# A change to a kernel

A Trainium2 kernel in raw Bass. Each change is traced through the code before it is run; then its result is given, and at the end why.

## The inputs

From the reference program:

~~~python
kernel_name = 'mk_gnn_preln_d2_gnn_r8_45eb65'
~~~

The reference program's inputs, by name, type and shape:

~~~text
x: float32 [12500, 64]
src: int32 [200000]
dst: int32 [200000]
edge_attr_64: float32 [200000, 64]
L0_gnn_W1l: float32 [64, 64]
L0_gnn_W1r: float32 [64, 64]
L0_gnn_b1: float32 [64]
L0_gnn_W2l: float32 [64, 64]
L0_gnn_W2r: float32 [64, 64]
L0_gnn_b2: float32 [64]
L1_gnn_W1: float32 [192, 64]
L1_gnn_b1: float32 [64]
L1_gnn_W2: float32 [64, 64]
L1_gnn_b2: float32 [64]
~~~

## The kernel

This version passes the check below. Parts that the changes do not touch are left out, as marked.

~~~python
from contextlib import ExitStack
import concourse.bass as bass
from concourse import mybir
P = 128
N = 12500
E = 200000
D = 64
D1 = D + 1
BT = 30
BE = BT * P
NB = -(-E // BE)
FULL = E // BE
REST = E - FULL * BE
REST_P = REST // BT
REST_T = REST - REST_P * BT
W = P
# ... lines 17 to 20 left out
GW = 7
GROUPS = WINDOWS // GW
SW = 2 * W
SW_SHIFT = 8
SRC_WINDOWS = -(-N // SW)
GU = 7
NG = SRC_WINDOWS // GU
# ... lines 28 to 31 left out
FETCHED = 2
RB = 2
ET = 6
ES = BT // ET
LAG = 2
CH = 8
ZC = 1264
PT = 10
PIECES = BT // PT
# ... lines 41 to 43 left out
PARTS = 3
# ... lines 45 to 49 left out
AX = mybir.AxisListType.X
# ... lines 51 to 53 left out
U32 = mybir.dt.uint32
# ... lines 55 to 57 left out
class Own:
    def __init__(self, nc, own, name):
        self.nc, self.own, self.name, self.all = nc, own, name, []
    def tmp(self, s, shape, dt=F32):
        return self.own.enter_context(self.nc.sbuf_tensor(f"{self.name}_{s}", shape, dt))
    def psum(self, s, shape, dt=F32):
        return self.own.enter_context(self.nc.psum_tensor(f"{self.name}_{s}", shape, dt))
    def sem(self, s):
        self.all.append(self.own.enter_context(self.nc.semaphore(f"{self.name}_{s}")))
        return self.all[-1]
    def clear(self):
        for sem in self.all:
            self.nc.gpsimd.sem_clear(sem)
    def sems(self, *names):
        return [self.sem(s) for s in names]
def several(n, make, s, *a):
    return [make(f"{s}{h}", *a) for h in range(n)]
def pair(make, s, *a):
    return several(2, make, s, *a)
def wait_alone(eng, sem, value):
    if not isinstance(value, int):
        value = eng.to_reg(value)
    eng.wait_ge(sem, 1)
    eng.wait_ge(sem, value)
def link(eng, ins, sem, value):
    ins.then_inc(sem, 1)
    eng.wait_ge(sem, value)
MANY = 1 << 20
# ... lines 86 to 103 left out
def norm_vector(dve, k, s, part_ready, between=None):
    n = WINDOWS // s.parts
    for i in range(s.parts):
# ... lines 107 to 109 left out
        dve.scalar_tensor_tensor(k.centred[:, part, :], wide(s.sum[:, part], 2, [P, n, D]), -1.0 / D, k.x[:, part, :],
                                 ALU.mult, ALU.add).then_inc(s.centred, 1)
    if between is not None:
        between()
    for i in range(s.parts):
        part = slice(i * n, (i + 1) * n)
        dve.wait_ge(s.squared, i + 1)
        last = dve.tensor_reduce(s.var[:, part], s.square[:, part, :], AX, ALU.add)
    link(dve, last, s.step, s.parts + 1)
    dve.tensor_scalar(s.var[:], s.var[:], 1.0 / D, EPS, ALU.mult, ALU.add).then_inc(s.var_ready, 1)
# ... lines 120 to 123 left out
    link(dve, dve.tensor_scalar(s.fix[:], s.fix[:], -0.5, 1.5, ALU.mult, ALU.add), s.step, s.parts + 5)
# ... lines 125 to 134 left out
class Norm:
    def __init__(self, k, o):
        self.parts = 7
        self.square = k.own
        self.sum, self.var, self.root, self.rough, self.fix = (o.tmp(t, [P, WINDOWS]) for t in ("sum", "var", "root", "rough", "fix"))
        self.step, self.centred, self.squared, self.var_ready, self.root_ready = o.sems("step", "centred", "squared", "var_ready", "root_ready")
def constants(nc, ctx, k):
    def sb(name, shape, dt=F32):
# ... lines 143 to 148 stand in the diff
    k.iota = sb("iota", [P, SW])
    k.iota_b, k.nodes_b = sb("iota_b", [P, P], BF16), sb("nodes_b", [P, SW], BF16)
    k.later_tile = sb("later_tile", [P, 2 * BT], BF16)
    k.part_no = sb("part_no", [P, 1])
    k.node_of = sb("node_of", [P, 2])
    k.spare_row = sb("spare_row", [P, BT])
    k.conv_w = [sb(f"conv{i}_w", [D, 2 * D]) for i in (1, 2)]
    k.conv_b = [sb(f"conv{i}_b", [P, D]) for i in (1, 2)]
# ... lines 157 to 163 left out
    k.first_row = sb("first_row", [P, NG, FETCHED])
    k.place = sb("place", [P, NB, BT], U16)
    k.slot_src = sb("slot_src", [P, NB, SRC_WINDOWS], BF16)
# ... lines 167 to 172 left out
    k.parts_table = dram("parts_table", [ROWS, PARTS * D], BF16)
    k.ids = dram("ids", [2, NB, BE], I32)
    k.b_table = dram("b_table", [ROWS + SW, PARTS * D], BF16)
    k.slot_rows = dram("slot_rows", [NB, SLOTS], BF16)
# ... lines 177 to 179 left out
def setup(nc, k, io):
    with ExitStack() as own:
# ... lines 182 to 199 left out
        x_landed = several(len(pieces), o.sem, "x_landed")
        ids_landed, ids_stored = ([o.sem(f"{s}_{what}") for s in ("src", "dst")] for what in ("landed", "stored"))
        cleared, ids_cleared, x_cleared, masks, w_landed, dst_float, src_float, relative, ids_turned, ids_kept = o.sems(
            "cleared", "ids_cleared", "x_cleared", "masks", "w_landed", "dst_float", "src_float", "relative", "ids_turned", "ids_kept")
        blocks_made, blocks_stored, offset_landed, row_landed, zeros_stored, w_turned, step, d_rows_made, d_rows_stored = o.sems(
# ... lines 205 to 209 left out
        def _(sp):
            def load_ids(name, to, landed):
                sp.dma_start(to[0:FULL], io[name][0:FULL * BE].rearrange("(q e) -> q e", e=BE)).then_inc(landed, 16)
                sp.dma_start(to[FULL:NB, 0:REST], io[name][FULL * BE:E].rearrange("(q e) -> q e", q=1)).then_inc(landed, 16)
# ... lines 214 to 231 left out
            sp.dma_start(offset_i[:], k.blocks[2:3, :].to_broadcast([P, NB])).then_inc(offset_landed, 16)
# ... lines 233 to 239 left out
        def _(act):
# ... lines 241 to 245 left out
            for to, name in ((k.conv_b[0], "L0_gnn_b1"), (k.conv_b[1], "L0_gnn_b2"), (k.edge_b1, "L1_gnn_b1")):
                act.dma_start(to[:], io[name].rearrange("(a d) -> a d", a=1).to_broadcast([P, D])).then_inc(w_landed, 16)
# ... lines 248 to 252 left out
            act.dma_start(windows_of_rows(k.b_table[ROWS:ROWS + SW, :]), zeros[:]).then_inc(zeros_stored, 16)
# ... lines 254 to 282 left out
        def _(pe):
            pe.wait_ge(masks, 3)
            pe.wait_ge(w_landed, 16 * 13)
            for i in range(4):
                mm = pe.transpose(w_ps[:, i, :], w_rows[:, i, :], k.ident[0:D, 0:D])
            mm.then_inc(w_turned, 1)
            for g in range(2 * half):
# ... lines 290 to 296 left out
                for t in range(t0, t1):
                    mm = pe.transpose(ids_ps[g % 2][:, t - t0, :], ids_f[1 - g // half].rearrange("q (p t) -> q t p", t=BT)[:, t, :],
# ... lines 299 to 344 left out
def project(nc, k, name, depth, weights, feed, relu, table, keep, steps=False, out=None, resident=False):
    with ExitStack() as own:
# ... lines 347 to 350 left out
        if not resident:
            rows = pair(o.tmp, "rows", [P, GW, PARTS, D], BF16) if split else pair(o.tmp, "rows", [P, GW, D])
        left = pair(o.tmp, "left", [P, GW, D]) if split else (None, None)
        turn_ps, rows_ps = pair(o.psum, "turn_ps", [P, GW + 1, P]), pair(o.psum, "rows_ps", [P, GW + 1, P])
# ... lines 355 to 361 left out
        last = GROUPS - 1
# ... lines 363 to 399 left out
        def _(pe):
            def turn(g, h, used, n):
# ... lines 402 to 404 left out
                for i in range(GW):
                    mm = pe.transpose(turn_ps[h][0:depth, i, :], stage[h][:, i, :], k.ident[:])
                mm.then_inc(turned, 1)
            def products(g, h, used, n):
# ... lines 409 to 411 left out
                for i in range(GW):
                    mm = pe.matmul(rows_ps[h][:, i, 0:cols], h_t[h][:, i, :], weights[:], start=True, stop=True)
# ... lines 414 to 455 left out
class Sorting:
# ... lines 457 to 464 left out
        self.hot = o.tmp("slot_hot", [P, BT, P], BF16)
# ... lines 466 to 471 left out
        self.rank_taken, self.rank_kept, self.rank_spread, self.hot_made, self.scattered, self.slots_taken, self.row_turned, self.row_made = o.sems(
            "rank_taken", "rank_kept", "rank_spread", "slot_hot_made", "scattered", "slots_taken", "row_turned", "row_made")
# ... lines 474 to 484 left out
    def plane(self, dve, c, h, n, i):
        shape = [P, BT, SRC_COLS // QUAD, QUAD]
        if i == 0:
            if n >= 1:
                dve.wait_ge(self.scattered, c)
            dve.wait_ge(self.member_made, c + 1)
        made = dve.tensor_tensor(self.planes[:, :, i, :].rearrange("p t (n q) -> p t n q", q=QUAD), self.member[:].rearrange("p t (n q) -> p t n q", q=QUAD),
                                 wide(self.number[h][:, 1 + i], 2, shape), ALU.mult)
        if i:
            made.then_inc(self.planes_made, 1)
    def count(self, pe, c, n):
# ... lines 496 to 498 left out
        for t in range(BT):
            mm = pe.matmul(self.count_ps[0:BT, 0:SRC_WINDOWS], self.k.later_tile[:, BT - 1 - t:2 * BT - 1 - t], self.member[:, t, 0:SRC_WINDOWS],
                           start=(t == 0), stop=(t == BT - 1))
        mm.then_inc(self.counted, 1)
    def keep_earlier(self, act, c, n):
        act.wait_ge(self.counted, c + 1)
        if n >= 1:
            act.wait_ge(self.ranked, PIECES * c)
        act.copy(self.earlier[:], self.count_ps[0:BT, 0:SRC_WINDOWS]).then_inc(self.earlier_kept, 1)
    def prefix(self, pe, c, n, j):
        tiles = range(j * PT, (j + 1) * PT)
        if j == 0:
            pe.wait_ge(self.earlier_kept, c + 1)
            if n == 0:
                pe.wait_ge(self.tables_made, 1)
        if n >= 1 or j:
            pe.wait_ge(self.ranks_kept, PIECES * c + j)
        to = self.rank_ps[:, 0:PT * SRC_WINDOWS].rearrange("p (t w) -> p t w", w=SRC_WINDOWS)
        pe.matmul(to, self.k.before_b[:], self.member[:, j * PT:(j + 1) * PT, 0:SRC_WINDOWS], start=True, stop=False, skip_group_check=True)
        for t in tiles:
            mm = pe.matmul(to[:, t - j * PT, :], self.tile_rows[:, t, :], self.earlier[:], start=False, stop=(t == tiles[-1]), skip_group_check=True)
        mm.then_inc(self.ranked, 1)
    def keep_ranks(self, act, c, n, j):
        act.wait_ge(self.ranked, PIECES * c + j + 1)
        if n >= 1 and j == 0:
            act.wait_ge(self.rank_taken, c)
        act.copy(self.ranks[:, j * PT:(j + 1) * PT, :].rearrange("p t w -> p (t w)"), self.rank_ps[:, 0:PT * SRC_WINDOWS]).then_inc(self.ranks_kept, 1)
    def choose(self, dve, c, n):
        dve.wait_ge(self.ranks_kept, PIECES * c + PIECES)
        dve.tensor_tensor(self.ranks[:], self.ranks[:], self.member[:, :, 0:SRC_WINDOWS], ALU.mult).then_inc(self.chosen_made, 1)
    def sum_chosen(self, dve, c, n):
# ... lines 530 to 532 left out
        dve.tensor_reduce(self.rank[:], self.ranks[:], AX, ALU.add).then_inc(self.rank_taken, 1)
    def keep_rank(self, act, c):
        wait_alone(act, self.rank_taken, c + 1)
        act.copy(self.rank_of[:, bass.ds(c, 1), :].rearrange("p c t -> p (c t)"), self.rank[:]).then_inc(self.rank_kept, 1)
    def spread_rank(self, dve, c):
        dve.wait_ge(self.rank_taken, c + 1)
        dve.tensor_copy(self.rank_quads[:], wide(self.rank[:], 2, [P, BT, QUAD])).then_inc(self.rank_spread, 1)
    def slots(self, dve, c, n, j):
        if j == 0:
            if n >= 1:
                dve.wait_ge(self.scattered, c)
            dve.wait_ge(self.rank_spread, c + 1)
        shape = [P, PT, P // QUAD, QUAD]
        dve.tensor_tensor(self.hot[:, j * PT:(j + 1) * PT, :].rearrange("p t (n q) -> p t n q", q=QUAD), wide(quads(self.k.iota_b[:]), 1, shape),
                          wide(self.rank_quads[:, j * PT:(j + 1) * PT, :], 2, shape), ALU.is_equal).then_inc(self.hot_made, 1)
    def scatter(self, pe, c, n, j):
        if j == 0:
            pe.wait_ge(self.planes_made, c + 1)
            if n >= 1:
                pe.wait_ge(self.slots_taken, c)
        pe.wait_ge(self.hot_made, PIECES * c + j + 1)
        to = self.slot_ps[:, 0:2 * SRC_WINDOWS].rearrange("p (i w) -> p i w", i=2)
        for t in range(j * PT, (j + 1) * PT):
            mm = pe.matmul(to, self.hot[:, t, :], self.planes[:, t, :, 0:SRC_WINDOWS], start=(t == 0), stop=(t == BT - 1))
        if j == PIECES - 1:
            mm.then_inc(self.scattered, 1)
    def turn(self, pe, c, n):
        wait_alone(pe, self.slots_taken, c + 1)
# ... lines 561 to 563 left out
    def take_slots(self, act, c, n):
# ... lines 565 to 570 left out
        act.copy(k.slot_dst[:, bass.ds(c, 1), :].rearrange("p c w -> p (c w)"), self.slot_ps[:, SRC_WINDOWS:2 * SRC_WINDOWS]).then_inc(self.slots_taken, 1)
    def take_row(self, act, c, n):
# ... lines 573 to 575 left out
        act.copy(self.row[:], self.row_ps[0:SRC_WINDOWS, 0:P]).then_inc(self.row_made, 1)
    def store_row(self, sp, c):
        sp.wait_ge(self.row_made, c + 1)
        sp.dma_start(self.k.slot_rows[bass.ds(c, 1), :].rearrange("c (w p) -> (c w) p", p=P), self.row[:]).then_inc(self.row_stored, 16)
    def put_places(self, dve):
# ... lines 581 to 585 left out
        for i, part in enumerate((slice(0, n), slice(n, NB))):
            m = part.stop - part.start
            link(dve, dve.scalar_tensor_tensor(place[:, 0:m], self.rank_of[:, part], float(SRC_WINDOWS), k.src_window[:, part], ALU.mult, ALU.add), self.step, 4 * i + 1)
            link(dve, dve.tensor_scalar(no_slot[:, 0:m], place[:, 0:m], float(SLOTS), float(1 << 18), ALU.is_ge, ALU.mult), self.step, 4 * i + 2)
            link(dve, dve.tensor_tensor(place[:, 0:m], place[:, 0:m], no_slot[:, 0:m], ALU.add), self.step, 4 * i + 3)
            link(dve, dve.tensor_tensor(k.place[:, part], place[:, 0:m], wide(k.spare_row[:], 1, [P, m, BT]), ALU.min), self.step, 4 * i + 4)
    def count_missed(self, dve):
# ... lines 593 to 595 left out
        link(dve, dve.tensor_reduce(self.missed[:], flags, AX, ALU.add), self.step, 10)
        dve.wait_ge(self.missed_summed, 1)
        dve.tensor_scalar(self.k.extra[:], self.rank_ps[0:1, 0:1], float(NB * BE - E), None, ALU.subtract)
    def sum_missed(self, pe):
        pe.wait_ge(self.ranks_kept, PIECES * NB)
        pe.wait_ge(self.step, 10)
        pe.matmul(self.rank_ps[0:1, 0:1], self.missed[:], self.k.iota[:, 1:2], start=True, stop=True).then_inc(self.missed_summed, 1)
def conv(nc, k, name, sorting):
# ... lines 604 to 616 stand in the diff
        zero = None if sorting else o.tmp("zero", [P, ZC])
# ... lines 618 to 628 stand in the diff
        begun, hot_t_made, hot_d_made, expanded, copied, reduced, summed, dst_ready, moved, added = o.sems(
            "begun", "hot_t_made", "hot_d_made", "expanded", "copied", "reduced", "summed", "dst_ready", "moved", "added")
        own.callback(o.clear)
        block = own.enter_context(nc.Block())
        ahead = 2 if sorting else 0
        def in_turn(eng, first, second):
            for b in range(-ahead, 1):
                first(b, b % 2, b)
# ... lines 637 to 643 left out
            with eng.Fori(1, pairs) as i:
# ... lines 645 to 651 left out
        def sorts(b, lag):
            return sorting and (not isinstance(b, int) or 0 <= b + lag < NB)
        @block.sync
        def _(sp):
            def load(b, n):
                if sorting:
                    s.store_row(sp, b)
                    sp.wait_ge(s.row_stored, 16 * (b + 1))
                for g in range(NG):
# ... lines 661 to 667 stand in the diff
                to = k.sorted.rearrange("(p r) d -> p (r d)", p=P)
                for i in range(RB * RING_ROWS * D // P // ZC):
                    sp.dma_start(to[:, i * ZC:(i + 1) * ZC], zero[:]).then_inc(zeros_stored, 16)
            with sp.Fori(1, NB) as b:
                load(b, MANY)
            if not sorting:
                sp.wait_ge(zeros_stored, 16 * (RB * RING_ROWS * D // P // ZC))
        @block.gpsimd
        def _(pool):
            pool.memset(k.acc[:], 0.0).then_inc(begun, 1)
            if sorting:
# ... lines 679 to 698 stand in the diff
            def expand(b, h, n, i):
                g, (u0, u1) = i // ns, steps[i // ns][i % ns]
                if i % ns == 0:
                    pe.wait_ge(hot_t_made, NG * b + g + 1)
                if n >= 1 or i >= 2:
                    pe.wait_ge(copied, bs * b + i - 1)
# ... lines 705 to 711 stand in the diff
                g, (u0, u1) = i // ns, steps[i // ns][i % ns]
                if i % ns == 0:
                    pe.wait_ge(hot_d_made, NG * b + g + 1)
                if i == 0 and n >= 2:
                    pe.wait_ge(summed, b - 1)
# ... lines 717 to 723 stand in the diff
                                       start=(i == 0 and u == 0 and v == 0), stop=(i == bs - 1 and u == GU - 1), skip_group_check=True)
                if i % ns == ns - 1:
                    mm.then_inc(reduced, 1)
            def move(b, n):
                pe.wait_ge(summed, b + 1)
                if n >= 1:
                    pe.wait_ge(added, b)
                to = [moved_ps[:, v * cols:(v + 2) * cols] for v in range(2)]
                of = block_sum[:, :, 0:cols]
                pe.matmul(to[0].rearrange("p (v d) -> p v d", v=2), moved_to[:, 0:P], of, start=True, stop=False, skip_group_check=True)
                pe.matmul(to[1].rearrange("p (v d) -> p v d", v=2), moved_to[:, P:SW], of, start=False, stop=True, skip_group_check=True).then_inc(moved, 1)
            def first(b, h, n):
                if n >= 0:
                    for i in range(cut):
                        expand(b, h, n, i)
                        if i < 2 and n >= 1:
# ... lines 740 to 758 stand in the diff
                c, m = b + 2, n if n == MANY else n + 2
                for i in range(cut, bs):
                    if n >= 0:
                        expand(b, h, n, i)
# ... lines 763 to 772 stand in the diff
                reduce(NB - 1, (NB - 1) % 2, MANY, i)
            move(NB - 1, MANY)
            if sorting:
                s.sum_missed(pe)
# ... lines 777 to 786 stand in the diff
                if n >= 2:
                    wait_alone(act, hot_d_made, NG * b - NG)
                act.copy(dst_of[h][:], wide(k.slot_dst[:, bass.ds(b, 1), :].rearrange("p b w -> p (b w)"), 2, [P, SRC_WINDOWS, QUAD])).then_inc(dst_ready, 1)
                if not sorting:
                    if n == 0:
# ... lines 792 to 808 stand in the diff
                        take_dst(b + 1, 1 - h, n if n == MANY else n + 1)
            def second(b, h, n):
# ... lines 811 to 820 stand in the diff
            if sorting:
                s.spread_numbers(act, 0, 0, 0)
# ... lines 823 to 829 stand in the diff
                number = NG * b + g
                hot, n_cols = (h + g) % 2, (GU - fetched[g]) * P
                dve.wait_ge(landed[g], 16 * (b + 1))
# ... lines 833 to 839 stand in the diff
                if n >= 1 or g >= 2:
                    dve.wait_ge(reduced, number - 1)
                same_number(dve, hot_d[hot], k.nodes_b[:] if sorting else nodes_ps[:, 0:SW // 2].bitcast(BF16), dst_of[h], g).then_inc(hot_d_made, 1)
            def take(b, h, n):
                dve.wait_ge(reduced, NG * b + NG)
                dve.tensor_scalar(moved_to[:], k.iota[:], k.shift_to[:, bass.ds(b, 1)], None, ALU.is_equal)
                both = sums[h][:, 0:2 * wide_cols].rearrange("p (v d) -> p v d", v=2)
                if sorting:
                    dve.tensor_copy(block_sum[:, :, D:D1], both[:, :, PARTS * D:])
                dve.tensor_reduce(block_sum[:, :, 0:D], both[:, :, 0:PARTS * D].rearrange("p v (i d) -> p v d i", i=PARTS), AX, ALU.add).then_inc(summed, 1)
            def add(b, n):
                at = dve.value_load(k.block_row[0:1, bass.ds(b, 1)], min_val=0, max_val=WINDOWS - 1)
                dve.wait_ge(moved, b + 1)
                if n >= 1:
                    dve.wait_ge(added, b)
                part = k.acc[:, bass.ds(at, 3), 0:cols]
                dve.tensor_tensor(part, part, moved_ps[:, 0:3 * cols].rearrange("p (v d) -> p v d", v=3), ALU.add).then_inc(added, 1)
            def first(b, h, n):
# ... lines 858 to 893 stand in the diff
                link(dve, dve.tensor_copy(nodes_ps[:, 0:SW // 2], k.nodes_b[:].bitcast(F32)), nodes_kept, 1)
                units = k.slot_src[:].rearrange("p b (g u) -> p b g u", u=GU)[:, :, :, GU - FETCHED:GU]
                dve.tensor_tensor(row_of[:], units, wide(k.first_row[:], 1, [P, NB, NG, FETCHED]), ALU.add).then_inc(rows_numbered, 1)
                make_hot(0, 0, 0, 0)
            in_turn(dve, first, second)
            take(NB - 1, (NB - 1) % 2, MANY)
            add(NB - 1, MANY)
            if sorting:
                s.count_missed(dve)
def sum_edges(nc, k, edge_attr):
    with ExitStack() as own:
        o = Own(nc, own, "edge")
        acc, sub = k.acc, ET * D
        attr, dst_row, rows = (several(ES, o.tmp, s, shape, dt) for s, shape, dt in (("attr", [P, sub], F32), ("dst_row", [P, ET * P], BF16), ("rows", [P, ET, D], F32)))
        attr_t, hot_b = pair(o.tmp, "attr_t", [P, ET // 2, P]), pair(o.tmp, "hot_b", [P, 2, ET * P], BF16)
        b_win, index = pair(o.tmp, "b_win", [P, 2, PARTS * D], BF16), pair(o.tmp, "index", [P, BT], U32)
        edges, slot_row = several(NG, o.tmp, "edges", [P, GU, D]), several(NG, o.tmp, "slot_row", [P, GU * P], BF16)
        hot_t, hot = pair(o.tmp, "hot_t", [P, 2, GU * P], BF16), pair(o.tmp, "hot", [P, GU, SW], BF16)
        left = pair(o.tmp, "left", [P, GW, D])
        parts = pair(o.tmp, "parts", [P, GU, PARTS, D1], BF16)
        src_of = pair(o.tmp, "src_of", [P, SRC_WINDOWS, QUAD], BF16)
        attr_ps, rows_ps, nodes_ps = o.psum("attr_ps", [P, 4, P]), pair(o.psum, "rows_ps", [P, CH, D]), o.psum("nodes_ps", [P, 512])
        a_ps, sums = pair(o.psum, "a_ps", [P, CH, D]), pair(o.psum, "sums", [P, 512])
        attr_landed, dst_landed, scattered = (several(ES, o.sem, s) for s in ("attr_landed", "dst_landed", "scattered"))
        edges_landed, row_landed = several(NG, o.sem, "edges_landed"), several(NG, o.sem, "row_landed")
        b_landed = pair(o.sem, "b_landed")
        turned, attr_ready, hot_b_made, product, rows_ready, index_made = o.sems("turned", "attr_ready", "hot_b_made", "product", "rows_ready", "index_made")
        split, a_first, a_second, src_ready, rest_landed, nodes_kept = o.sems("split", "a_first", "a_second", "src_ready", "rest_landed", "nodes_kept")
        hot_t_made, expanded, totaled, first_made, left_made, second_made, third_made, summed, added = o.sems(
# ... lines 923 to 961 left out
        def _(sp):
            last = edge_attr[FULL * BE:FULL * BE + REST_P * BT, :].rearrange("(p t) d -> p (t d)", t=BT)
            rest = edge_attr[FULL * BE + REST_P * BT:E, :].rearrange("(p t) d -> p (t d)", p=1)
            def load(b, h, n, j):
                if n >= 1:
                    sp.wait_ge(turned, ES * (b - 1) + j + 1)
                if isinstance(b, int) and b == NB - 1:
# ... lines 969 to 972 left out
                    sp.dma_start(attr[j][0:REST_P, :], last[:, j * sub:(j + 1) * sub]).then_inc(attr_landed[j], 16)
                else:
                    sp.dma_start(attr[j][:], edge_attr[0:FULL * BE, :].rearrange("(p t) d -> p (t d)", t=BT)[bass.ds(b * P, P), j * sub:(j + 1) * sub]).then_inc(attr_landed[j], 16)
                if j == 0:
# ... lines 977 to 979 left out
                    sp.dma_start(b_win[h][:], windows_of_rows(k.b_table[bass.ds(least, SW), :])).then_inc(b_landed[h], 16)
                if n >= 1:
                    sp.wait_ge(hot_b_made, ES * (b - 1) + j + 1)
                sp.dma_start(dst_row[j][:], k.dst_rows[bass.ds(b, 1), j * ET * P:(j + 1) * ET * P].to_broadcast([P, ET * P])).then_inc(dst_landed[j], 16)
            def take(b, h, n, j):
# ... lines 985 to 989 left out
                sp.dma_start(slot_row[j][:], k.slot_rows[bass.ds(at, 1), j * GU * P:(j + 1) * GU * P].to_broadcast([P, GU * P])).then_inc(row_landed[j], 16)
                sp.wait_ge(totaled, NG * at + j + 1)
                sp.dma_start(edges[j][:], k.sorted[h * RING_ROWS:h * RING_ROWS + SLOTS, :].rearrange("(i w) d -> i w d", w=SRC_WINDOWS)[:, j * GU:(j + 1) * GU, :]).then_inc(edges_landed[j], 16)
# ... lines 993 to 1017 left out
        def _(pe):
            pe.sem_inc(expanded, 2)
            pe.sem_inc(summed, 4)
            def turn(b, h, n, j):
# ... lines 1022 to 1025 left out
                for i in range(ET // 2):
                    mm = pe.transpose(attr_ps[:, i, :], attr[j][:, i * P:(i + 1) * P], k.ident[:])
                mm.then_inc(turned, 1)
            def products(b, h, n, j):
# ... lines 1030 to 1039 left out
                for t in range(ET):
                    for v in range(2):
                        for i in range(PARTS):
                            mm = pe.matmul(rows_ps[to][:, t, :], hot_b[to][:, v, t * P:(t + 1) * P], b_win[h][:, v, i * D:(i + 1) * D],
                                           start=False, stop=(t == ET - 1 and v == 1 and i == PARTS - 1), skip_group_check=True)
                mm.then_inc(product, 1)
            def expand(b, h, j):
# ... lines 1047 to 1049 left out
                for u in range(GU):
                    for v in range(2):
                        for i in range(PARTS):
                            mm = pe.matmul(a_ps[at][:, u, :], hot_t[at][:, v, u * P:(u + 1) * P], k.parts[:, 2 * (GU * j + u) + v, i, :],
                                           start=(v == 0 and i == 0), stop=(v == 1 and i == PARTS - 1))
                mm.then_inc(expanded, 1)
            def sum_up(b, g, at):
                number = NG * b + g
                pe.wait_ge(third_made, number + 1 + NG + 1)
                for w in range(2 * GU):
# ... lines 1060 to 1063 left out
                    for i in range(PARTS):
                        n = D1 if i == 0 else D
                        mm = pe.matmul(to[:, 0:n], hot[at][:, u, v * P:(v + 1) * P], parts[at][:, u, i, 0:n], start=(i == 0), stop=(i == PARTS - 1), skip_group_check=True)
# ... lines 1067 to 1141 left out
        def _(dve):
# ... lines 1143 to 1149 left out
            def make_hot_b(b, h, n, j):
# ... lines 1151 to 1154 left out
                for v in range(2):
                    last = dve.tensor_scalar(hot_b[(h + j) % 2][:, v, :], dst_row[j][:], k.node_of[:, v:v + 1], None, ALU.is_equal)
# ... lines 1157 to 1168 left out
            def make_hot_t(b, g, at):
# ... lines 1170 to 1172 left out
                for v in range(2):
                    last = dve.tensor_scalar(hot_t[at][:, v, :], slot_row[g][:], k.node_of[:, v:v + 1], None, ALU.is_equal)
# ... lines 1175 to 1183 left out
            def make_hot(b, h, g, at):
                number = NG * b + g
                if g == 0:
                    dve.wait_ge(src_ready, b + 1)
                dve.wait_ge(summed, 2 * number + 2)
                same_number(dve, hot[at], nodes_ps[:, 0:SW // 2].bitcast(BF16), src_of[h], g)
# ... lines 1190 to 1236 left out
def add_missed(nc, k, name, io, table, cols, edges):
    with ExitStack() as own:
# ... lines 1239 to 1241 left out
        row_no, other_no, attr_no = (o.tmp(s, [P, BT], U32) for s in ("row_no", "other_no", "attr_no"))
        real, missed, key_window, key_node = (o.tmp(s, [P, BT]) for s in ("real", "missed", "key_window", "key_node"))
        edge_no, block_start = o.tmp("edge_no", [P, BT]), o.tmp("block_start", [P, NB])
        got, other, attr = o.tmp("got", [P, PARTS, D], BF16), o.tmp("other", [P, PARTS, D], BF16), o.tmp("attr", [P, P])
        attr_t, rest, row = o.tmp("attr_t", [D, P]), o.tmp("rest", [P, D]), o.tmp("row", [P, D1])
        hot_node, hot_window, spread = o.tmp("hot_node", [P, P]), o.tmp("hot_window", [P, half]), o.tmp("spread", [P, half, cols])
        banks = several(half // per_bank, o.psum, "bank", [P, 512])
        attr_ps = o.psum("attr_ps", [P, 512])
        table_stored, tables_made, ids_landed, ids_taken, index_made = o.sems("table_stored", "tables_made", "ids_landed", "ids_taken", "index_made")
        got_landed, other_landed, attr_landed, rows_taken = o.sems("got_landed", "other_landed", "attr_landed", "rows_taken")
# ... lines 1252 to 1285 left out
        def _(pe):
            with missing(pe):
                with pe.Fori(0, 2) as part:
                    wait_alone(pe, cleared, part + 1)
                    with pe.Fori(0, NB) as b:
                        for t in range(BT):
# ... lines 1292 to 1298 left out
                            for i, bank in enumerate(banks):
                                mm = pe.matmul(bank[:, 0:per_bank * cols], hot_node[:], spread[:, i * per_bank:(i + 1) * per_bank, :].rearrange("p w d -> p (w d)"),
# ... lines 1301 to 1303 left out
        def _(dve):
            with missing(dve):
# ... lines 1306 to 1310 left out
                with dve.Fori(0, 2) as part:
                    for bank in banks:
                        last = dve.memset(bank[:], 0.0)
                    last.then_inc(cleared, 1)
                    with dve.Fori(0, NB) as b:
                        number = part * NB + b
                        done = number * (6 + per_tile * BT)
# ... lines 1318 to 1320 left out
                        dve.tensor_scalar(attr_no[:], edge_no[:], block_start[:, bass.ds(b, 1)], float(E - 1), ALU.add, ALU.min).then_inc(index_made, 1)
# ... lines 1322 to 1329 left out
                        for t in range(BT):
                            tile, at = number * BT + t, done + 6 + per_tile * t
                            dve.wait_ge(got_landed, tile * 16 + 16)
# ... lines 1333 to 1353 left out
                    for i, bank in enumerate(banks):
                        to = k.acc[:, bass.ds(part * half + i * per_bank, per_bank), 0:cols]
                        last = dve.tensor_tensor(to, to, bank[:, 0:per_bank * cols].rearrange("p (w d) -> p w d", d=cols), ALU.add)
# ... lines 1357 to 1360 left out
def second_norm(nc, k, acc):
    with ExitStack() as own:
        o = Own(nc, own, "norm1")
        norm, mean_ready, x_ready = Norm(k, o), o.sem("mean_ready"), o.sem("x_ready")
# ... lines 1365 to 1382 left out
def program(nc, io, out):
    k = Core()
    shape = [P, GW, D]
    with ExitStack() as ctx:
        constants(nc, ctx, k)
        acc = k.acc
        def feed_norm(dve, stage, g, step):
            return dve.scalar_tensor_tensor(stage[:], k.centred[:, group(g), :], 0.0, wide(k.rstd[:, group(g)], 2, shape), ALU.max, ALU.mult)
        def keep_own(bias):
            def keep(dve, part, g, rows, step):
                return dve.tensor_tensor(k.own[:, group(g), :], part, wide(bias[:], 1, shape), ALU.add)
            return keep
        def feed_mean(dve, stage, g, step):
            link(dve, dve.tensor_tensor(stage[:], acc[:, group(g), 0:D], wide(k.inv_count[:, group(g)], 2, shape), ALU.mult), step, g + 1)
            return dve.tensor_tensor(stage[:], stage[:], k.own[:, group(g), :], ALU.add)
        def keep_x(dve, part, g, rows, step):
            return dve.tensor_tensor(k.x[:, group(g), :], k.x[:, group(g), :], part, ALU.add)
        def feed_sums(dve, stage, g, step):
            return dve.tensor_copy(stage[:], acc[:, group(g), :])
        def keep_out(dve, part, g, rows, step):
            link(dve, dve.tensor_tensor(rows[:], part, wide(k.inv_count[:, group(g)], 2, shape), ALU.mult), step, g + 1)
            return dve.tensor_tensor(rows[:], rows[:], k.x[:, group(g), :], ALU.add)
        with ExitStack() as own:
            k.own = own.enter_context(nc.sbuf_tensor("own_part", [P, WINDOWS, D], F32))
            k.numbers = own.enter_context(nc.sbuf_tensor("numbers", [P, NB, 3, BT], BF16))
# ... lines 1408 to 1414 stand in the diff
            conv(nc, k, "conv2", False)
            add_missed(nc, k, "missed2", io, k.parts_table, D, False)
            with nc.sbuf_tensor("centred2", [P, WINDOWS, D], F32) as k.centred:
                second_norm(nc, k, acc)
                k.own = acc[:].rearrange("p w d -> p (w d)")[:, 0:WINDOWS * D].rearrange("p (w d) -> p w d", d=D)
                project(nc, k, "edge_in", D, k.edge_ends, feed_norm, False, k.b_table, keep_own(k.edge_b1))
        sum_edges(nc, k, io["edge_attr_64"])
        add_missed(nc, k, "missed3", io, k.parts_table, D1, True)
        project(nc, k, "edge_out", D1, k.edge_out, feed_sums, False, None, keep_out, steps=True, out=out)
# ... lines 1424 to 1440 left out
~~~

## The check

Each version is built for the chip and then run in the instruction-level simulator with its race detector on. The run must end, and the outputs must be finite and agree with the reference within bounds. A version can fail by a data race, a semaphore race, a deadlock, NaN or inf, wrong values, a read of memory that it has not written, or a refusal by the build. The simulator fills memory that was never written with NaN and refuses most reads of bytes that still belong to an earlier tile.

## Change 1, to the kernel above

~~~diff
--- before.py
+++ after.py
@@ -143,6 +143,7 @@
         return ctx.enter_context(nc.sbuf_tensor(name, shape, dt))
     def dram(name, shape, dt=F32):
         return nc.dram_tensor(name, shape, dt).ap()
+    k.got_landed = several(NG, lambda name: ctx.enter_context(nc.semaphore(name)), "got_landed")
     k.ident = sb("ident", [P, P])
     k.ident_b = sb("ident_b", [P, P], BF16)
     k.before_b, k.ones_b = sb("before_b", [P, P], BF16), sb("ones_b", [P, P], BF16)
@@ -604,13 +605,14 @@
     with ExitStack() as own:
         o = Own(nc, own, name)
         cols = D1 if sorting else D
-        fetched = [0 if sorting else 1 + g % 2 for g in range(NG)]
+        fetched = [1 + g % 2 for g in range(NG)]
         steps = [[(u, min(u + 2, GU - n)) for u in range(0, GU - n, 2)] for n in fetched]
         ns = len(steps[0])
-        bs, cut, banks, bufs = NG * ns, 10 if sorting else 8, 2 if sorting else 3, 4 if sorting else 3
-        assert all(len(s) == ns for s in steps) and bs % banks == 0 and bs % bufs == 0
+        bs, cut, banks, bufs, most = NG * ns, 8, 2 if sorting else 3, 3, (GU - min(fetched)) * P
+        assert all(len(s) == ns for s in steps) and 2 * bs % banks == 0 and bs % bufs == 0
         s = Sorting(k, o) if sorting else None
-        slot_row, hot_t, hot_d = several(NG, o.tmp, "slot_row", [P, GU * P], BF16), pair(o.tmp, "hot_t", [P, 2, GU * P], BF16), pair(o.tmp, "hot_d", [P, GU, SW], BF16)
+        slot_row = [o.tmp(f"slot_row{g}", [P, (GU - n) * P], BF16) for g, n in enumerate(fetched)]
+        hot_t, hot_d = pair(o.tmp, "hot_t", [P, 2, most], BF16), pair(o.tmp, "hot_d", [P, GU, SW], BF16)
         rows = several(bufs, o.tmp, "rows", [P, 2, PARTS * D + 2], BF16)
         dst_of = pair(o.tmp, "dst_of", [P, SRC_WINDOWS, QUAD], BF16)
         block_sum, moved_to = o.tmp("block_sum", [P, 2, D1]), o.tmp("moved_to", [P, SW])
@@ -618,11 +620,15 @@
         zero_made, zeros_stored = (None, None) if sorting else o.sems("zero_made", "zeros_stored")
         wide_cols = PARTS * D + (1 if sorting else 0)
         rows_ps, sums = several(banks, o.psum, "rows_ps", [P, 512]), pair(o.psum, "sums", [P, 512])
-        if not sorting:
-            got, index = [o.tmp(f"got{g}", [P, n, PARTS * D], BF16) for g, n in enumerate(fetched)], pair(o.tmp, "index", [P, NG * FETCHED], U32)
+        got, index = [o.tmp(f"got{g}", [P, n, PARTS * D + 2], BF16) for g, n in enumerate(fetched)], pair(o.tmp, "index", [P, NG, FETCHED], U32)
+        got_landed = k.got_landed
+        o.all += got_landed
+        index_made, rows_numbered = o.sems("index_made", "rows_numbered")
+        if sorting:
+            row_no = o.tmp("row_no", [P, NG, FETCHED])
+        else:
             row_of = o.tmp("row_of", [P, NB, NG, FETCHED])
-            got_landed = several(NG, o.sem, "got_landed")
-            rows_numbered, index_made, nodes_kept = o.sems("rows_numbered", "index_made", "nodes_kept")
+            nodes_kept = o.sem("nodes_kept")
             nodes_ps = o.psum("nodes_ps", [P, 512])
         moved_ps = s.slot_ps[:, 256:512] if sorting else o.psum("moved_ps", [P, 512])[:, 256:512]
         landed = several(NG, o.sem, "landed")
@@ -661,7 +667,7 @@
                     if n >= 1:
                         sp.wait_ge(hot_t_made, NG * (b - 1) + g + 1)
                     n_cols = (GU - fetched[g]) * P
-                    sp.dma_start(slot_row[g][:, 0:n_cols], k.slot_rows[bass.ds(b, 1), g * GU * P:g * GU * P + n_cols].to_broadcast([P, n_cols])).then_inc(landed[g], 16)
+                    sp.dma_start(slot_row[g][:], k.slot_rows[bass.ds(b, 1), g * GU * P:g * GU * P + n_cols].to_broadcast([P, n_cols])).then_inc(landed[g], 16)
             load(0, 0)
             if not sorting:
                 sp.wait_ge(zero_made, 1)
@@ -679,20 +685,33 @@
                 pool.tensor_copy(s.tile_rows[:], wide(k.ident_b[0:BT, 0:BT], 2, [BT, BT, P])).then_inc(s.tables_made, 1)
             else:
                 pool.memset(zero[:], 0.0).then_inc(zero_made, 1)
-                def fetch(b, h, n):
-                    wait_alone(pool, index_made, b + 1)
-                    for g in range(NG):
-                        if n >= 1:
-                            wait_alone(pool, reduced, NG * (b - 1) + g + 1)
-                        for f in range(fetched[g]):
-                            at = FETCHED * (g + 1) - fetched[g] + f
-                            pool.indirect_dma_start(got[g][:, f, :], None, k.parts_table, bass.IndirectOffsetOnAxis(ap=index[h][:, at:at + 1], axis=0)).then_inc(got_landed[g], 16)
-                for b in range(2):
-                    fetch(b, b, b)
-                with pool.Fori(1, NB // 2) as i:
-                    for h in range(2):
-                        fetch(2 * i + h, h, MANY)
-                fetch(NB - 1, (NB - 1) % 2, MANY)
+            def number_rows(b, h, n):
+                if n >= 2:
+                    wait_alone(pool, reduced, NG * (b - 1))
+                wait_alone(pool, s.slots_taken, b + 1)
+                units = k.slot_src[:, bass.ds(b, 1), :].rearrange("p b (g u) -> p (b g) u", u=GU)[:, :, GU - FETCHED:GU]
+                pool.tensor_tensor(row_no[:], units, k.first_row[:], ALU.add).then_inc(rows_numbered, 1)
+                wait_alone(pool, rows_numbered, b + 1)
+                pool.tensor_copy(index[h][:], row_no[:]).then_inc(index_made, 1)
+            def fetch(b, h, n):
+                if sorting:
+                    number_rows(b, h, n)
+                wait_alone(pool, index_made, b + 1)
+                for g in range(NG):
+                    if n >= 1:
+                        wait_alone(pool, reduced, NG * (b - 1) + g + 1)
+                    for f in range(fetched[g]):
+                        at = FETCHED - fetched[g] + f
+                        pool.indirect_dma_start(got[g][:, f, 0:PARTS * D], None, k.parts_table, bass.IndirectOffsetOnAxis(ap=index[h][:, g, at:at + 1], axis=0)).then_inc(got_landed[g], 16)
+            if sorting:
+                pool.wait_ge(begun, 2)
+            for b in range(2):
+                fetch(b, b, b)
+            with pool.Fori(1, NB // 2) as i:
+                for h in range(2):
+                    fetch(2 * i + h, h, MANY)
+            fetch(NB - 1, (NB - 1) % 2, MANY)
+            if not sorting:
                 pool.tensor_tensor(k.x[:], k.x[:], wide(k.conv_b[1][:], 1, [P, WINDOWS, D]), ALU.add)
         @block.tensor
         def _(pe):
@@ -705,7 +724,7 @@
                 for u in range(u0, u1):
                     at = (u - u0) * PARTS * D
                     for v in range(2):
-                        mm = pe.matmul(rows_ps[i % banks][:, at:at + PARTS * D], hot_t[(h + g) % 2][:, v, u * P:(u + 1) * P],
+                        mm = pe.matmul(rows_ps[(bs * h + i) % banks][:, at:at + PARTS * D], hot_t[(h + g) % 2][:, v, u * P:(u + 1) * P],
                                        k.parts[:, 2 * (GU * g + u) + v].rearrange("p i d -> p (i d)"), start=(v == 0), stop=(v == 1))
                 mm.then_inc(expanded, 1)
             def reduce(b, h, n, i):
@@ -717,7 +736,7 @@
                 here = [(u, rows[i % bufs][:, u - u0, 0:wide_cols]) for u in range(u0, u1)]
                 if i % ns == ns - 1 and fetched[g]:
                     pe.wait_ge(got_landed[g], 16 * fetched[g] * (b + 1))
-                    here += [(GU - fetched[g] + f, got[g][:, f, :]) for f in range(fetched[g])]
+                    here += [(GU - fetched[g] + f, got[g][:, f, 0:wide_cols]) for f in range(fetched[g])]
                 for u, row in here:
                     for v in range(2):
                         mm = pe.matmul(sums[h][:, v * wide_cols:(v + 1) * wide_cols], hot_d[(h + g) % 2][:, u, v * P:(v + 1) * P], row,
@@ -740,19 +759,22 @@
                             reduce(b - 1, 1 - h, n if n == MANY else n - 1, bs - 2 + i)
                         if i >= 2:
                             reduce(b, h, n, i - 2)
+                        if i in (1, 2, 4) and sorts(b, 1):
+                            s.scatter(pe, b + 1, n if n == MANY else n + 1, i // 2)
                         if i == 5 and sorts(b, 2):
                             s.count(pe, b + 2, n if n == MANY else n + 2)
-                        if i in (1, 3) and sorts(b, 1):
-                            s.scatter(pe, b + 1, n if n == MANY else n + 1, (i + 1) // 2)
-                        if i == 8 and sorts(b, 1):
+                        if i == 6 and sorts(b, 2):
+                            s.prefix(pe, b + 2, n if n == MANY else n + 2, 0)
+                        if i == 7 and sorts(b, 1):
                             s.turn(pe, b + 1, n if n == MANY else n + 1)
-                        if i == cut - 2 and n >= 1:
+                        if i == cut - 1 and n >= 1:
                             move(b - 1, n if n == MANY else n - 1)
                 else:
-                    for j in range(1, PIECES):
+                    for j in range(PIECES):
                         if sorts(b, 1):
                             s.scatter(pe, b + 1, n + 1, j)
                     s.count(pe, b + 2, n + 2)
+                    s.prefix(pe, b + 2, n + 2, 0)
                     if sorts(b, 1):
                         s.turn(pe, b + 1, n + 1)
             def second(b, h, n):
@@ -763,10 +785,8 @@
                         reduce(b, h, n, i - 2)
                     if not sorts(b, 2):
                         continue
-                    if i in (cut, cut + 2, cut + 4):
-                        s.prefix(pe, c, m, (i - cut) // 2)
-                    if i == bs - 1:
-                        s.scatter(pe, c, m, 0)
+                    if i in (cut, cut + 2):
+                        s.prefix(pe, c, m, 1 + (i - cut) // 2)
             in_turn(pe, first, second)
             for i in (bs - 2, bs - 1):
                 pe.wait_ge(copied, bs * (NB - 1) + i + 1)
@@ -777,10 +797,10 @@
         @block.scalar
         def _(act):
             act.wait_ge(begun, 2)
-            def copy_rows(b, i):
+            def copy_rows(b, h, i):
                 n = steps[i // ns][i % ns][1] - steps[i // ns][i % ns][0]
                 act.wait_ge(expanded, bs * b + i + 1)
-                act.copy(rows[i % bufs][:, 0:n, 0:PARTS * D], rows_ps[i % banks][:, 0:n * PARTS * D].rearrange("p (u d) -> p u d", u=n)).then_inc(copied, 1)
+                act.copy(rows[i % bufs][:, 0:n, 0:PARTS * D], rows_ps[(bs * h + i) % banks][:, 0:n * PARTS * D].rearrange("p (u d) -> p u d", u=n)).then_inc(copied, 1)
             def take_dst(b, h, n):
                 if sorting:
                     wait_alone(act, s.slots_taken, b + 1)
@@ -792,17 +812,19 @@
                         act.wait_ge(rows_numbered, 1)
                     if n >= 2:
                         wait_alone(act, reduced, NG * (b - 1))
-                    act.copy(index[h][:], row_of[:, bass.ds(b, 1)].rearrange("p b g f -> p (b g f)")).then_inc(index_made, 1)
+                    act.copy(index[h][:], row_of[:, bass.ds(b, 1)].rearrange("p b g f -> p (b g) f")).then_inc(index_made, 1)
             if not sorting:
                 take_dst(0, 0, 0)
             def first(b, h, n):
                 for i in range(cut):
                     if n >= 0:
-                        copy_rows(b, i)
-                    if i == 6 and sorts(b, 1):
+                        copy_rows(b, h, i)
+                    if i == 5 and sorts(b, 2):
+                        s.keep_earlier(act, b + 2, n if n == MANY else n + 2)
+                    if i == 5 and sorts(b, 1):
                         s.take_slots(act, b + 1, n if n == MANY else n + 1)
-                    if i == cut - 2 and sorts(b, 2):
-                        s.keep_earlier(act, b + 2, n if n == MANY else n + 2)
+                    if i == cut - 1 and sorts(b, 2):
+                        s.keep_ranks(act, b + 2, n if n == MANY else n + 2, 0)
                     if i == cut - 1 and sorts(b, 1):
                         s.take_row(act, b + 1, n if n == MANY else n + 1)
                     if i == cut - 1 and (not isinstance(b, int) or b + 1 in range(NB)):
@@ -811,10 +833,10 @@
                 m = n if n == MANY else n + 2
                 for i in range(cut, bs):
                     if n >= 0:
-                        copy_rows(b, i)
-                    if i in (cut + 1, cut + 3, cut + 5) and sorts(b, 2):
-                        s.keep_ranks(act, b + 2, m, (i - cut - 1) // 2)
-                    if i == bs - 3 and sorts(b, 2):
+                        copy_rows(b, h, i)
+                    if i in (cut + 1, cut + 3) and sorts(b, 2):
+                        s.keep_ranks(act, b + 2, m, 1 + (i - cut - 1) // 2)
+                    if i == bs - 2 and sorts(b, 2):
                         s.keep_rank(act, b + 2)
                     if i == bs - 2 and sorts(b, 3):
                         s.spread_numbers(act, b + 3, 1 - h, n if n == MANY else n + 3)
@@ -823,7 +845,7 @@
             in_turn(act, first, second)
         @block.vector
         def _(dve):
-            for r in rows:
+            for r in rows + got:
                 last = dve.memset(r[:], 1.0)
             last.then_inc(begun, 1)
             def make_hot(b, h, n, g):
@@ -833,7 +855,7 @@
                 if n >= 1 or g >= 2:
                     dve.wait_ge(expanded, ns * number - ns)
                 for v in range(2):
-                    last = dve.tensor_scalar(hot_t[hot][:, v, 0:n_cols], slot_row[g][:, 0:n_cols], k.node_of[:, v:v + 1], None, ALU.is_equal)
+                    last = dve.tensor_scalar(hot_t[hot][:, v, 0:n_cols], slot_row[g][:], k.node_of[:, v:v + 1], None, ALU.is_equal)
                 last.then_inc(hot_t_made, 1)
                 if g == 0:
                     dve.wait_ge(dst_ready, b + 1)
@@ -858,36 +880,34 @@
                 m = n if n == MANY else n + 2
                 if n >= 0:
                     make_hot(b, h, n, 1)
+                if sorts(b, 1):
+                    s.slots(dve, b + 1, n if n == MANY else n + 1, PIECES - 1)
                 if sorts(b, 2):
                     s.members(dve, b + 2, h, m)
+                if n >= 0:
+                    make_hot(b, h, n, 2)
                 if n >= 1:
                     take(b - 1, 1 - h, n if n == MANY else n - 1)
-                if n >= 0:
-                    make_hot(b, h, n, 2)
-                if sorts(b, 2):
-                    s.plane(dve, b + 2, h, m, 0)
             def second(b, h, n):
                 m = n if n == MANY else n + 2
                 for g in range(3, NG):
                     if n >= 0:
                         make_hot(b, h, n, g)
-                    if g == 3 and n >= 1:
+                    if g in (3, 4) and sorts(b, 2):
+                        s.plane(dve, b + 2, h, m, g - 3)
+                    if g == 4 and n >= 1:
                         add(b - 1, n if n == MANY else n - 1)
-                    if g == 3 and sorts(b, 2):
-                        s.plane(dve, b + 2, h, m, 1)
-                    if g == 4 and sorts(b, 2):
+                    if g == 5 and sorts(b, 2):
                         s.choose(dve, b + 2, m)
-                    if g == 5 and sorts(b, 2):
+                    if g == 6 and sorts(b, 2):
                         s.sum_chosen(dve, b + 2, m)
-                    if g == 6 and sorts(b, 2):
-                        s.spread_rank(dve, b + 2)
-                        s.slots(dve, b + 2, m, 0)
                     if g == 5 and sorting and isinstance(b, int) and b == NB - 2:
                         s.put_places(dve)
                 if not isinstance(b, int) or b + 1 in range(NB):
                     make_hot(b + 1, 1 - h, n if n == MANY else n + 1, 0)
                 if sorts(b, 2):
-                    for j in range(1, PIECES):
+                    s.spread_rank(dve, b + 2)
+                    for j in range(PIECES - 1):
                         s.slots(dve, b + 2, m, j)
             dve.wait_ge(begun, 2)
             if not sorting:
@@ -1408,7 +1428,7 @@
             k.src_window, k.src_no, k.dst_no = (k.numbers[:, :, i, :] for i in range(3))
             with nc.sbuf_tensor("centred", [P, WINDOWS, D], F32) as k.centred:
                 setup(nc, k, io)
-                project(nc, k, "conv1_in", D, k.conv_w[0], feed_norm, False, None, keep_own(k.conv_b[0]), resident=True)
+                project(nc, k, "conv1_in", D, k.conv_w[0], feed_norm, False, k.parts_table, keep_own(k.conv_b[0]), resident=True)
             conv(nc, k, "conv1", True)
             add_missed(nc, k, "missed1", io, k.parts_table, D1, False)
             project(nc, k, "conv2_in", D, k.conv_w[1], feed_mean, True, k.parts_table, keep_x, steps=True, resident=True)
~~~

### Trace

1. The hunks, in order.
- `constants`: seven `got_landed` semaphores are made on `ctx`.
- `conv` head: `fetched` is [1,2,1,2,1,2,1] for both convs. `cut` is 8, `bufs` 3. `slot_row` and `hot_t` shrink.
- Tiles: `got` gains 2 columns, `index` becomes [P,7,2], `row_no` is new. `o.all += got_landed`.
- Pool: `number_rows` is new and `fetch` serves both convs.
- PE and ACT: the bank is `(bs * h + i) % banks`; `got` is read to `wide_cols`; the scatter, prefix, turn, move, keep and take positions move.
- DVE: `got` is memset; slots, plane, take, add, choose and spread_rank move.
- `program`: `conv1_in` receives `k.parts_table`.

2. Counts. NB = 53, SRC_WINDOWS = 49, NG = 7. With n=1, `range(0, 6, 2)` gives 3 steps; with n=2, `range(0, 5, 2)` gives (0,2),(2,4),(4,5), also 3. So ns = 3 and bs = 21. The assertions hold: 42 % 2 = 0, 42 % 3 = 0, 21 % 3 = 0.

3. Can an expand overwrite a live `rows_ps` bank, now that 21 is odd and conv1 has two? Block 0 ends at i=20 in bank 0; block 1 starts at (21+0)%2 = 1. Alternation continues across blocks. `pe.wait_ge(copied, bs * b + i - 1)` means that copy number−2, the bank's previous user, has finished. ACT uses the same index. Conv2 keeps i % 3.

4. Three `rows` buffers in conv1: copy i writes the buffer that reduce i−3 read. PE order is expand(i−1), reduce(i−3), expand(i). `copy_rows` waits `expanded` ≥ bs*b+i+1. The Trainium skill's TensorE page states that matmuls start and complete in program order, so reduce(i−3) is over. At a boundary, copy 0 needs reduce 18 of the old block, issued at its i=20, before expand 0. Ordered.

5. The count column: conv1 reads `got[g][:, f, 0:wide_cols]`, 193 columns, while the DMA writes 192. Who writes column 192? `for r in rows + got` memsets all 194 to 1.0. Pool has `pool.wait_ge(begun, 2)` before any fetch, so the memset cannot overwrite landed rows. In conv2 that wait is absent, but `index_made` comes from ACT, which began with `act.wait_ge(begun, 2)`.

6. `number_rows` operands: the `slot_src` slice is [P,7,2], as are `first_row`, `row_no` and `index[h]`. All are SBUF, so Pool may touch them. `slot_src` for b is written by `take_slots`, whose last copy raises `slots_taken`; the wait is for b+1. Pool waits `rows_numbered` before the cast, so no Q7 completion is assumed. Rewriting `row_no` follows the `index_made` wait in the previous `fetch`.

7. Reuse of `index[h]`: for b≥2, `reduced` ≥ 7(b−1) says block b−2 is reduced, and each reduce waited for `16 * fetched[g] * (b + 1)`. Those DMAs have therefore read their offsets. Writing `got[g]` waits for `reduced` ≥ 7(b−1)+g+1. The old column 2(g+1)−n+f equals the new [g, 2−n+f]. For g=6, unit 6, the window is 48, whose last row is 12543. The definition of ROWS and the writer of `first_row` are left out; conv2 reads the same table by the same numbers.

8. Table for conv1: does `parts_table` hold the rows before fetching? `project` with `resident=True` and this table is the form that conv2_in uses, directly before conv2. Its store lines are left out. Nothing printed ties them to `steps` or `keep_x`.

9. Semaphore reuse: `got_landed` counts from 0 in both convs because `o.clear` runs after conv1's block, and conv1's last reduces waited for the full totals. Other blocks separate the two uses.

10. Scatter in the new order, block c = B+2. DVE makes slots(c,0) and (c,1) at the end of second(B), slots(c,2) after `make_hot(B+1, 1)`. PE scatters c at i = 1, 2, 4 of B+1, with `i // 2` = 0, 1, 2. That `make_hot` needs `reduced` ≥ 7(B+1), delivered by reduce(B,20) at i=1, before the scatter there. No cycle. Writing `hot` again waits `scattered` ≥ c+1, as does plane 0 for `planes`.

11. `moved_ps` shares a bank with `slot_ps`; `move` starts with `start=True`, clearing the bank's bits. Does it fall inside a scatter group? Scatter ends at i=4, move comes at i=7, after `turn`, which waits `slots_taken`. Thus ACT's read is also done. Could the later `add` (g=4) collide with the next scatter? Scatter(c,0) needs hot_made from slots(c,0), which DVE runs after add(B−1). Closed on both sides.

12. Prefix chain, middle trip: PE count(c) i=5; ACT `keep_earlier` then `take_slots` i=5; prefix 0 i=6; `keep_ranks` 0 at ACT i=7; prefix 1 at i=8, prefix 2 at i=10; `keep_ranks` 1 and 2 at i=9 and 11. Count needs members(c), which DVE issues before make_hot(B,2). PE expand 6 needs copies 0..4, finished before ACT blocks. Move at i=7 needs take(B−1), after make_hot(B,2), which asks for expanded 21B+3 and reduced 7B+1, both available by i=4. `keep_ranks(c, 0)` waits `rank_taken` ≥ c, from the previous step, so `ranks` is not overwritten early.

13. Later: choose at g=5 needs 3c+3 ranks, raised at ACT i=11; make_hot 5 asks for expanded 21B+12. `keep_rank` at i=19 needs sum_chosen, after make_hot 6 (expanded 21B+15, reduced 7B+5). Expand 20 needs copies 0..18 only. It advances.

14. First trips: b=−2 does members(0), count(0), all prefixes, slots(0,0..1). b=−1 does slots(0,2), scatter(0) whole, count(1), prefix(1,0), turn(0). ACT does keep_earlier(1), take_slots(0), keep_ranks(1,0), take_row(0), take_dst(0). Pool's fetch(0) then runs freely, feeding reduce(0,2). Last trips: at b=52 no sort remains; move(51) waits `summed` and `added`; fetch(52) needs slots_taken 53, from step 51.

15. Space in conv1: `got` adds 10·388 = 3880 B, `index` and `row_no` about 170 B; `slot_row` loses 2560, `hot_t` 1024, `rows` 776. Net is about −310 B. No bank is added. The PSUM tensors of `Sorting` are left out.

16. Forecast: no fault appears. The riskiest new access is Pool's indirect fetch in conv1 beside the moved scatters; `wait_alone(pool, s.slots_taken, b + 1)` and the `reduced` waits close it. The remaining doubt is in the unseen store of `project` and Pool's register use in the longer loop. A pass is expected.

Verdict before the run: it passes the check (chance of passing: 77 in 100).

### Result

The version deadlocked.

~~~text
DeadlockException: Deadlock detected!
simulate(): machine quiescent with 19 timeline(s) still parked — deadlock:
  The program has branches, so an instruction said to be still to come may never run.
  Core 0: PL is stuck at I-7538 (DMACopy, kernel.py:705): it waits for descriptor-ring space: Sem102 is 176 and must be >= 1024.
  Core 0: ACT is stuck at I-9589 (TensorCopy, kernel.py:803): conv2_expanded (Sem232)
~~~

## Trying a fix

Pool is stuck in a DMA issue, on ring space: Sem102 is 176 and must be >= 1024. ACT waits on `conv2_expanded` (Sem232) as a result; the rest of the message is cut. A `got_landed` semaphore with one fetch per block gains 16 * 53 = 848 in conv1, and 848 + 176 = 1024. So Sem102 is likely one of these, with all 11 conv2 fetches landed, and the ring account still includes conv1. The change made the seven semaphores common to both convs, yet `o.all += got_landed` clears them after conv1. Step 9 checked only the kernel's own waits. The count has to run on through both convs: conv2's wait starts 53 blocks later, and the clear moves to the end of the program. Other printed semaphores are made anew per block.

~~~diff
--- before.py
+++ after.py
@@ -145,4 +145,6 @@
         return nc.dram_tensor(name, shape, dt).ap()
     k.got_landed = several(NG, lambda name: ctx.enter_context(nc.semaphore(name)), "got_landed")
+    for sem in k.got_landed:
+        ctx.callback(nc.gpsimd.sem_clear, sem)
     k.ident = sb("ident", [P, P])
     k.ident_b = sb("ident_b", [P, P], BF16)
@@ -623,5 +625,5 @@
         got, index = [o.tmp(f"got{g}", [P, n, PARTS * D + 2], BF16) for g, n in enumerate(fetched)], pair(o.tmp, "index", [P, NG, FETCHED], U32)
         got_landed = k.got_landed
-        o.all += got_landed
+        past = 0 if sorting else NB
         index_made, rows_numbered = o.sems("index_made", "rows_numbered")
         if sorting:
@@ -736,5 +738,5 @@
                 here = [(u, rows[i % bufs][:, u - u0, 0:wide_cols]) for u in range(u0, u1)]
                 if i % ns == ns - 1 and fetched[g]:
-                    pe.wait_ge(got_landed[g], 16 * fetched[g] * (b + 1))
+                    pe.wait_ge(got_landed[g], 16 * fetched[g] * (b + 1 + past))
                     here += [(GU - fetched[g] + f, got[g][:, f, 0:wide_cols]) for f in range(fetched[g])]
                 for u, row in here:
~~~

Without the clear between the convs, Sem102 would read 848 + 176 = 1024 where the ring wait stood. Conv2's matmuls wait for 16 * fetched[g] * (b + 54), which only conv2's own fetches can complete; the largest count is 3392. The clear at the exit of `ctx` follows all blocks. No space is added. A later ring wait in `sum_edges`, or a fault behind this one in conv2, remains possible, but a pass is likely. Chance of passing: 82 in 100.

The patched version passed the check.

The pass bears out that, while both convs share the semaphores, the clear between them is the fault; semaphores made anew in each conv were not tried, so it does not show that the count has to run on. The patched version was not run on a chip. The patch cures the mismatch: it adds no wait and keeps every fetch and overlap of the change. It gives up only the clear between the convs. The callback at the exit of `ctx` was not tested alone, and "follows all blocks" rests partly on left-out lines 1424 to 1440.

## Why change 1 failed

The rule that decides the case is that the descriptor-ring wait of a Pool DMA counts the increments of a semaphore that Pool DMAs raise, here from the program's start, and `sem_clear` does not reset that account. It comes from the numbers in the message and from the run that passed; the message does not state it in words. Whether the ring wait is an instruction that a chip would run is not settled. Before the change, of the two convs only conv2 fetched, with semaphores of its own.

The trace in hindsight. Step 9 went wrong: "`got_landed` counts from 0 in both convs because `o.clear` runs after conv1's block". It checked the kernel's own waits, for which a restart at zero is right, and assumed that nothing else counts on these semaphores.

No step asked what the issue of 371 + 159 = 530 indirect DMAs per conv needs from the ring, or how its space is reclaimed. Step 16 left only doubts about the unseen store of `project` and Pool's register use, and its "no fault appears" rested partly on step 9.

The printed code gave the signal: the same `k.got_landed` feeds the `then_inc(got_landed[g], 16)` of `indirect_dma_start` in two convs, with a `sem_clear` between them.

To carry over. When semaphores incremented by Pool (SWDGE) DMAs become shared between phases, check that nothing clears them in between: a `sem_clear` does not reset the descriptor-ring wait's count of their increments. One way that passed here is to let the count run on and offset the later phase's waits.
